# A change to a kernel

A Trainium2 kernel in raw Bass. Each change is traced through the code before it is run; then its result is given, and at the end why.

## The inputs

The reference program's inputs, by name, type and shape:

~~~text
x: float32 [625, 1024]
src: int32 [10625]
dst: int32 [10625]
edge_type_8: int32 [10625]
edge_weight: float32 [10625]
L0_gnn_W: float32 [1024, 1024]
L0_mix_Wq: float32 [1024, 1024]
L0_mix_Wk: float32 [1024, 1024]
L0_mix_Wv: float32 [1024, 1024]
L0_mix_proj: float32 [1024, 256]
L0_ffn_router_w: float32 [1024, 16]
L0_ffn_router_b: float32 [16]
L0_ffn_w_gate: float32 [16, 1024, 1408]
L0_ffn_w_up: float32 [16, 1024, 1408]
L0_ffn_w_down: float32 [16, 1408, 1024]
L0_ffn_sw_gate: float32 [1024, 1408]
L0_ffn_sw_up: float32 [1024, 1408]
L0_ffn_sw_down: float32 [1408, 1024]
L1_gnn_weight: float32 [8, 1024, 1024]
L1_gnn_root: float32 [1024, 1024]
L1_gnn_bias: float32 [1024]
L1_gnn_w_gate: float32 [2048, 1024]
L1_gnn_b_gate: float32 [1024]
L1_mix_Wqkv: float32 [1024, 3072]
L1_mix_bqkv: float32 [3072]
L1_mix_Wout: float32 [1024, 1024]
L1_mix_bout: float32 [1024]
L1_mix_omega: float32 [64, 256]
L1_ffn_w_router: float32 [1024, 8]
L1_ffn_w1: float32 [8, 1024, 64]
L1_ffn_w3: float32 [8, 1024, 64]
L1_ffn_w2: float32 [8, 64, 1024]
L1_ffn_ws1: float32 [1024, 64]
L1_ffn_ws3: float32 [1024, 64]
L1_ffn_ws2: float32 [64, 1024]
~~~

## The kernel

This version passes the check below. Parts that the changes do not touch are left out, as marked.

~~~python
import concourse.bass as bass
from concourse import mybir
ALU = mybir.AluOpType
ACT = mybir.ActivationFunctionType
F32 = mybir.dt.float32
F32R = mybir.dt.float32r
BF16 = mybir.dt.bfloat16
I32 = mybir.dt.int32
U32 = mybir.dt.uint32
U16 = mybir.dt.uint16
I16 = mybir.dt.int16
AX = mybir.AxisListType.X
N, D, T, TP = 625, 1024, 5, 125
# ... lines 14 to 50 left out
    def wait_ge(self, sig, *key):
        v = sig.n if not key else sig.at.get(key[0], 0) if self.counting else sig.at[key[0]]
        if v > self.had.get(sig.name, 0):
            self.e.wait_ge(sig.sem, v)
            self.had[sig.name] = v
# ... lines 56 to 89 left out
    def before(self, key, i=None):
# ... lines 91 to 157 left out
def ts(e, out, x, s1, s2, op0, op1=None):
    return e.tensor_scalar(out, x, s1, s2, op0) if op1 is None else e.tensor_scalar(out, x, s1, s2, op0, op1)
def stt(e, out, x, s, y, op0, op1):
    return e.scalar_tensor_tensor(out=out, in0=x, scalar=s, in1=y, op0=op0, op1=op1)
def lo_of(e, lo, src, hi):
    return e.tensor_tensor(lo, src, hi.bitcast(F32), ALU.subtract)
# ... lines 164 to 169 left out
class Program:
# ... lines 171 to 194 left out
    def memory(self, nc):
# ... lines 196 to 254 left out
        for i, n in enumerate(("s1", "s2")):
# ... lines 256 to 259 left out
        for i, n in enumerate(("s3", "s4")):
# ... lines 261 to 288 left out
        at("xn", R1, 5120)
# ... lines 290 to 404 left out
    def s(self, name):
        if name not in self.sigs:
            self.sigs[name] = Sig(self.nc, name)
        return self.sigs[name]
    def landed(self, name):
        name = "landed_" + RAWS.get(name, name)
        if name not in self.sigs:
            self.sigs[name] = Sig(self.nc, name, 16)
        return self.sigs[name]
    def weights(self):
# ... lines 415 to 433 left out
        def unit(i, region):
# ... lines 435 to 437 left out
            elif kind == "up":
# ... lines 439 to 576 left out
    def sync(self, e):
# ... lines 578 to 585 left out
        for c in self.W.all:
# ... lines 587 to 600 left out
            elif c.region == 1 and c.raw in ("er0", "er1"):
                q.wait_ge(self.s("aggregated"), T - 1)
            elif c.region == 1:
                q.wait_ge(self.s("product"), self.last0)
                q.wait_ge(*self.low(self.last0))
            elif c.region == 2:
                q.wait_ge(*self.low(self.last1))
            elif c.region == 3:
# ... lines 609 to 630 left out
    def a_place(self, q, c):
        if c.over:
            q.wait_ge(self.s("product"), c.over.key)
        elif c.key in (("rw1", 0), ("zgate", 1, 0, 3)):
            q.wait_ge(self.s("x_with"), ("bg", T - 1))
        elif c.key == ("w1", 0):
            q.wait_ge(self.s("summed"), (NW - 1, 1))
        elif c.region == 3:
            q.wait_ge(self.s("product"), ("block", 7, {"ws0": 4, "ws1": 12}[c.slot]))
        elif c.region == 1 and c.slot != "es2":
            q.wait_ge(self.s("x_plus_xn"), T - 1)
            q.wait_ge(self.landed("placed"), 2 * T - 1)
        elif c.region and c.slot:
# ... lines 644 to 688 left out
    def t_nat(self, q, name, h, nk, lhs, ready=None, more=(), slot=None, last=None):
# ... lines 690 to 695 left out
        for i in range((nk + 1) // 2):
# ... lines 697 to 702 left out
            for at, (j, t) in enumerate(steps):
# ... lines 704 to 713 left out
                elif at == len(steps) - 1:
# ... lines 715 to 809 left out
        e, m, S = q.e, self.m, self.s("sorted")
# ... lines 811 to 865 left out
    def v_ends(self, q, name, nb, size, scan):
        e, m, ps, S = q.e, self.m, self.ps, self.s("sorted")
# ... lines 868 to 870 left out
        before, total = ps.one(b, TP, 0, nb), ps.one(b, TP, 64, nb)
# ... lines 872 to 881 left out
        tt(e, nch[:, 1:], end[:, 1:], end[:, 0:nb - 1], ALU.subtract).then_inc(*S.up())
        tt(e, base[:, 1:], base[:, 1:], had[:, 0:nb - 1], ALU.subtract).then_inc(*S.up())
# ... lines 884 to 892 left out
        tt(e, nch, end, nch, ALU.subtract).then_inc(*S.up())
# ... lines 894 to 899 left out
        e, S = q.e, self.s("sorted")
# ... lines 901 to 910 left out
        e, m, S = q.e, self.m, self.s("sorted")
# ... lines 912 to 923 left out
        e, S = q.e, self.s("sorted")
# ... lines 925 to 936 left out
        e, m, S = q.e, self.m, self.s("sorted")
# ... lines 938 to 987 left out
    def layernorm_of(self, L):
        return ([self.m["xn"][0:TP, t * D:(t + 1) * D] for t in range(T)] if L == 1 else
                [self.m[f"lnx{t}"][0:TP, :] for t in range(T)] if L in (0, 2) else [self.m[f"lnt{t}"][0:TP, :] for t in range(T)]), L == 0
    def T_free(self, q, L):
        if L == 1:
            q.wait_ge(self.s("aggregated"), T - 1)
        elif L == 2:
            q.wait_ge(self.s("product"), self.last1)
        elif L == 3:
# ... lines 997 to 1036 left out
    def v_layernorm(self, q, L):
        e, m, ps = q.e, self.m, self.ps
        buf, keep = self.layernorm_of(L)
        S = self.s("deviation")
# ... lines 1041 to 1065 left out
        def norm(t):
# ... lines 1067 to 1069 left out
            ts(e, buf[t], x[:, t, :], m["mv"][0:TP, 2 * t:2 * t + 1], rs[:, t:t + 1], ALU.subtract, ALU.mult).then_inc(*self.s("normalized").up((L, t)))
# ... lines 1071 to 1107 left out
        S = self.s("mix0_sums")
# ... lines 1109 to 1357 left out
    def p_adjacency(self, q):
# ... lines 1359 to 1362 left out
        for c in range(NW):
            if c > 11:
                q.wait_ge(self.s("sources_weighted"), ("low", c - 12))
            elif c > 6:
# ... lines 1367 to 1459 left out
    def v_route(self, q, R, step):
        e, m, ps, S = q.e, self.m, self.ps, self.s("routed")
# ... lines 1462 to 1479 left out
        if step == 2:
# ... lines 1481 to 1486 left out
            tt(e, lg, lg, wide(m5), ALU.subtract).then_inc(*S.up((R, "shifted")))
# ... lines 1488 to 1517 left out
        e, m, S = q.e, self.m, self.s("routed")
# ... lines 1519 to 1529 left out
    def v_places(self, q, step):
        e, m, ps, S = q.e, self.m, self.ps, self.s("routed")
# ... lines 1532 to 1541 left out
        if step == 7:
# ... lines 1543 to 1550 left out
            tt(e, sd, sg, sdp, ALU.subtract).then_inc(*S.up())
# ... lines 1552 to 1563 left out
        for t in {8: (0, 1), 9: (2, 3), 10: (4,)}.get(step, ()):
# ... lines 1565 to 1567 left out
            tt(e, self.x[:, c], self.x[:, c], m["xn"][0:TP, c], ALU.add).then_inc(*self.s("x_plus_xn").up(t))
# ... lines 1569 to 1573 left out
    def t_unit(self, q, i):
# ... lines 1575 to 1577 left out
        elif kind == "up":
# ... lines 1579 to 1584 left out
    def a_unit(self, q, i):
# ... lines 1586 to 1593 left out
        elif kind == "up":
# ... lines 1595 to 1602 left out
    def v_unit(self, q, i):
# ... lines 1604 to 1607 left out
        elif kind == "up":
# ... lines 1609 to 1856 left out
    def p_experts(self, q):
# ... lines 1858 to 1860 left out
        for i in range(2 * T):
            q.wait_ge(self.s("normalized"), (1, i // 2))
            to = bass.IndirectOffsetOnAxis(ap=m["sdi"][0:TP, i:i + 1].bitcast(U32), axis=0)
            e.indirect_dma_start(self.ei[:, :], to, m["xn"][0:TP, (i // 2) * D:(i // 2 + 1) * D], None).then_inc(*self.landed("placed").up(i))
# ... lines 1865 to 1882 left out
    def p_keep(self, q):
        for t in range(T):
            q.wait_ge(self.s("normalized"), (2, t))
            for f, g in shares(TP):
                q.e.dma_start(self.d_xn[f:g, t * D:(t + 1) * D], self.m[f"lnx{t}"][f:g, :]).then_inc(*self.landed("kept_rows").up(t))
# ... lines 1888 to 1930 left out
    def v_rows(self, q, c):
        m = self.m
        q.wait_ge(self.s("rows_high"), c)
        stt(q.e, m[f"gl{c % NR}"], m[f"gr{c % NR}"], m["gw"][:, c:c + 1], m[f"gh{c % NH}"].bitcast(F32), ALU.mult, ALU.subtract).then_inc(*self.s("rows_low").up(c))
# ... lines 1935 to 1946 left out
    def p_rows(self, q):
# ... lines 1948 to 1954 left out
        for c in range(NW):
            if c >= NR:
                q.wait_ge(self.s("summed"), (c - NR, 1))
            elif c > 1:
# ... lines 1959 to 2139 left out
    def a_z(self, q, nm, p):
# ... lines 2141 to 2150 left out
        else:
            q.wait_ge(self.landed("kept_rows"), T - 1)
            q.wait_ge(self.s("x_with"), "bout")
# ... lines 2154 to 2257 left out
    def v_attention(self, q):
# ... lines 2259 to 2263 left out
        q.wait_ge(self.landed("kept_rows"), T - 1)
        q.wait_ge(self.s("x_with"), "bout")
# ... lines 2266 to 2301 left out
    def part(self, kh, t):
        return lambda k: self.Tt(4 * kh + k, t)
# ... lines 2304 to 2306 left out
    def jobs(self, n):
        two_of = lambda g, lhs, start, tag=None: [(g, i, lhs(i), start, tag) for i in range(2)]
        return {"B11": two_of("Y", lambda i: self.part(0, i), True) + [("V", 0, self.part(0, 4), True, None)],
                "T1": two_of("Z", lambda i: self.mixed("s1", i), True),
                "T2": two_of("Y", lambda i: self.mixed("s2", i), False, "p1"),
                "B21": two_of("X", lambda i: self.part(1, i), True) + [("V", 0, self.part(1, 4), False, None)],
                "T3": two_of("Y", lambda i: self.mixed("s3", i), False, "u2") + [("V", 1, self.part(0, 4), True, None)],
                "B22": two_of("Z", lambda i: self.mixed("s4", i), False, "c22") + [("V", 1, self.mixed("s5", 0, TP), False, None)],
# ... lines 2315 to 2321 left out
    def t_blocks(self, q, r):
# ... lines 2323 to 2326 left out
        for s, (n, j) in enumerate(STEPS):
# ... lines 2328 to 2339 left out
            for x, k in steps:
                g, i, lhs, start, tag = jobs[x]
                if j == k == 0:
# ... lines 2343 to 2345 left out
                    elif tag:
# ... lines 2347 to 2352 left out
                elif last:
# ... lines 2354 to 2364 left out
    def a_relations(self, q):
# ... lines 2366 to 2375 left out
        for r in range(1, 8):
            for s in range(NSTEP):
                if s + 2 < NSTEP:
                    self.a_block_high(q, r, s + 2)
                elif r < 7:
                    self.a_block_high(q, r + 1, s + 2 - NSTEP)
                elif s == NSTEP - 2:
# ... lines 2383 to 2385 left out
                self.a_block_leaves(q, r, s)
    def a_mixed(self, q, n):
        q.wait_ge(self.s("mixed"), n)
        q.e.activation(self.m[f"s{n}_h"], self.m[f"s{n}"], ACT.Copy).then_inc(*self.s("high").up(("mixed", n)))
    def v_mixed(self, q, n):
        q.wait_ge(self.s("high"), ("mixed", n))
        if n < 3:
            q.wait_ge(self.s("mixed"), 2 * n)
        lo_of(q.e, self.m[f"s{n}_l"], self.m[f"s{n}"], self.m[f"s{n}_h"]).then_inc(*self.s("low").up(("mixed", n)))
    def a_block_high(self, q, r, s):
        n, j = STEPS[s]
        hi, src, _ = self.block(r, s)
        if n[0] == "B":
            q.wait_ge(self.landed(f"{n}_{j}"), r)
        else:
            q.wait_ge(self.s("block_mixed"), (r, n, j))
        over = self.before_block(r, s, 3)
        if over:
            q.wait_ge(self.s("product"), over)
        else:
            q.wait_ge(*((self.s("x_with"), ("xn", T - 1)), (self.s("x_with"), "bout"), (self.s("counted"), 0))[s])
        q.e.activation(hi, src, ACT.Copy).then_inc(*self.s("high").up(("block", r, s)))
    def v_block_low(self, q, r, s):
        hi, src, lo = self.block(r, s)
        q.wait_ge(self.s("high"), ("block", r, s))
        lo_of(q.e, lo, src, hi).then_inc(*self.s("low").up(("block", r, s)))
    def v_block_mixed(self, q, r, n, j):
        m = self.m
        x, y, op = {"T1": ("B12", "B11", ALU.subtract), "T2": ("B22", "T1", ALU.subtract), "T3": ("B12", "B22", ALU.subtract),
                    "T4": ("B21", "T2", ALU.subtract)}[n]
        if r > 1:
            q.wait_ge(self.s("product"), ("block", r - 1, STEPS.index((n, j))))
        elif n in ("T1", "T2") and (n, j) != ("T1", 0):
            q.wait_ge(self.s("product"), ("rel", 0, 1, {("T1", 1): 2, ("T2", 0): 2, ("T2", 1): 3}[n, j]))
        elif (n, j) == ("T4", 0):
            q.wait_ge(self.s("product"), ("rel", 0, 1, 3))
        for z in (x, y):
            if z[0] == "B":
                q.wait_ge(self.landed(f"{z}_{j}"), r)
            else:
                q.wait_ge(self.s("block_mixed"), (r, z, j))
        if n == "T3":
            q.wait_ge(self.s("block_mixed"), (r, "T1", j))
        tt(q.e, m[f"{n}_{j}"], m[f"{x}_{j}"], m[f"{y}_{j}"], op).then_inc(*self.s("block_mixed").up((r, n, j)))
    def y_at(self, h, t):
        return self.m["y"][0:TP, t * D + h * 512:t * D + (h + 1) * 512]
    def a_leave(self, q, h, t):
        q.wait_ge(self.s("product"), ("rel", 0, h, "t", t))
        q.e.activation(self.y_at(h, t), self.ps.one(self.ps.group["rel", 0, h][t], TP), ACT.Copy).then_inc(*self.ps.out(("rel", 0, h), t))
    def a_block_leaves(self, q, r, s):
        ps = self.ps
        copies = {1: ("Y", "p1", [(0, 0), (0, 1)]), 5: ("Y", "u2", [(1, 0), (1, 1)]), 8: ("Y", "u3", [(1, 2), (1, 3)]),
                  9: ("V", None, [(0, 4)]), 11: ("V", None, [(1, 4)]), 13: ("Y", "c21", [(0, 2), (0, 3)])}
        if s not in copies:
            return
        g, tag, places = copies[s]
        for x, (h, t) in enumerate(places):
            i = x if g == "Y" else h
            q.wait_ge(self.s("product"), ("block", r, s, x if g == "Y" else 2))
            q.wait_ge(self.landed(f"y_{t}"), r - 1)
            q.e.activation(self.y_at(h, t), ps.one(ps.group[g, r][i], TP), ACT.Copy).then_inc(*ps.out((g, r), i, tag))
    def v_block_leaves(self, q, r, s):
        ps = self.ps
        sums = {8: ("Z", "c22", "u3", 3, [(1, 2), (1, 3)]), 9: ("X", None, "p1", 9, [(0, 0), (0, 1)]), 11: ("Z", "c12", "u2", 11, [(1, 0), (1, 1)])}
        if s not in sums:
            return
        g, tag, had, step, places = sums[s]
        for i, (h, t) in enumerate(places):
            q.wait_ge(self.s("product"), ("block", r, step, i))
            q.wait_ge(*ps.done(("Y", r), i, had))
            y = self.y_at(h, t)
            tt(q.e, y, ps.one(ps.group[g, r][i], TP), y, ALU.add).then_inc(*ps.out((g, r), i, tag))
    def v_relations(self, q):
        for h in range(2):
            for i in range(4):
                self.v_low(q, ("rel", 0, h, i))
                if h == 0:
                    self.v_edges(q, i)
                    if i > 1:
                        self.v_add(q, 2 * (i - 2))
# ... lines 2466 to 2490 stand in the diff
        self.v_block_mixed(q, 1, "T1", 1)
        self.v_block_low(q, 1, 1)
        self.v_mixed(q, 2)
        for j in range(2):
            self.v_block_mixed(q, 1, "T2", j)
        for r in range(1, 8):
            for s in range(NSTEP):
                if s + 2 < NSTEP:
                    self.v_block_low(q, r, s + 2)
                elif r < 7:
                    self.v_block_low(q, r + 1, s + 2 - NSTEP)
                elif s == NSTEP - 2:
                    self.v_low(q, ("qkv", 8), 1)
                self.v_block_leaves(q, r, s)
                if s < 2:
                    self.v_block_mixed(q, r, "T4", s)
                if s == 0:
                    for j in range(2):
                        self.v_block_mixed(q, r, "T3", j)
                if r == 1 and s in (1, 3, 4):
                    self.v_mixed(q, {1: 3, 3: 4, 4: 5}[s])
                if r == 1 and s > 4 and s % 2:
                    self.v_counts(q, (s - 5) // 2)
                if s > 9 and r < 7:
                    self.v_block_mixed(q, r + 1, *(("T1", 0), ("T1", 1), ("T2", 0), ("T2", 1))[s - 10])
        self.v_weights(q)
        q.e.memset(self.m["sd"][:, 0:1], 1.0).then_inc(*self.s("row_weights").up())
        q.e.tensor_scalar(self.m["gtl"], self.m["gtl"], -1.0, None, ALU.mult).then_inc(*self.s("row_weights").up(1))
    def v_edges(self, q, step):
        e, m = q.e, self.m
        seb = m["seb"].rearrange("p (c f) -> p c f", f=4)
        S = self.s("edge_columns")
        if step == 0:
            q.wait_ge(self.landed("edges_again"), 0)
            ts(e, m["gidx"], seb[:, :, 0], 0.0, None, ALU.max).then_inc(*S.up())
            ts(e, m["gdst"], seb[:, :, 2], 0.0, None, ALU.max).then_inc(*S.up("indices"))
            e.tensor_copy(m["gtl"], seb[:, :, 1]).then_inc(*S.up("targets"))
            tt(e, m["ohr"].rearrange("p (c r) -> p c r", r=8), self.iota[:, 0:8].unsqueeze(1).to_broadcast([128, NW, 8]),
               seb[:, :, 3].unsqueeze(2).to_broadcast([128, NW, 8]), ALU.is_equal).then_inc(*S.up("relations"))
            q.wait_ge(S, "targets")
        n = NCB // 2
        a = step % 2 * n
        tt(e, m[f"csel{step // 2}"].rearrange("p (c n) -> p c n", c=NCB)[:, a:a + n, :], self.iota[:, 0:128].unsqueeze(1).to_broadcast([128, n, 128]),
           m["gtl"][:, step * n:(step + 1) * n].unsqueeze(2).to_broadcast([128, n, 128]), ALU.is_equal).then_inc(*self.s("count_targets").up(step))
    def v_counted(self, q):
        ps = self.ps
        q.wait_ge(self.s("counted"), 0)
        for i in range(2):
            q.e.tensor_copy(self.m["cs"][0:TP, i * NCB * 8:(i + 1) * NCB * 8], ps.one(ps.group["cnt"][i], TP, 0, NCB * 8)).then_inc(*ps.out("cnt", i))
    def v_counts(self, q, t):
        e, m, ps = q.e, self.m, self.ps
        S = self.s("counts")
        cs, ct, inv = m["cs"][0:TP, :], m["ct"][0:TP, :], m["inv"][0:TP, :]
        for i in range(2):
            q.wait_ge(*ps.done("cnt", i))
        by = lambda z: z.rearrange("p (g k) -> p g k", g=NG)
        q.wait_ge(S)
        stt(e, by(ct), m["gblk"][0:TP, :].unsqueeze(2).to_broadcast([TP, NG, GC * 8]), float(t), by(cs), ALU.is_equal, ALU.mult).then_inc(*S.up())
        q.wait_ge(S)
        e.tensor_reduce(inv[:, t * 8:(t + 1) * 8], ct.rearrange("p (c r) -> p r c", r=8), AX, ALU.add).then_inc(*S.up())
        if t == T - 1:
            q.wait_ge(S)
            ts(e, inv, inv, 1.0, None, ALU.max).then_inc(*S.up())
            q.wait_ge(S)
            e.reciprocal(inv, inv).then_inc(*S.up("inv"))
    def v_weights(self, q):
        e, m = q.e, self.m
        by = lambda n: m[n].rearrange("p (c r) -> p c r", r=8)
        q.wait_ge(self.landed("row_weights"), NW - 1)
        tt(e, by("wrow"), by("wrow"), by("ohr"), ALU.mult).then_inc(*self.s("row_weights").up())
        q.wait_ge(self.s("row_weights"))
        e.tensor_reduce(m["gw"], by("wrow"), AX, ALU.add).then_inc(*self.s("row_weights").up(0))
    def p_relations(self, q):
        e, m = q.e, self.m
        q.wait_ge(self.landed("edges"), EC - 1)
# ... lines 2566 to 2571 stand in the diff
        for c in range(NW):
            g = 28 + 2 * c // 3
# ... lines 2574 to 2591 stand in the diff
            q.wait_ge(*self.ps.done(("ln", 2, T - 1), kh, "low"))
        tt(q.e, z, h0, h1, ALU.add).then_inc(*S.up())
        for i, x in enumerate((l0, l1)):
            q.wait_ge(S)
            tt(q.e, z, z, x, ALU.add).then_inc(*S.up(*([5] if i else [])))
    def v_add(self, q, n):
        t = n // 2
        x = rows(self.x, T)[:, t, :]
        if n % 2:
            q.wait_ge(self.landed("row"), "bout")
            q.wait_ge(self.s("x_with"), ("xn", t))
            tt(q.e, x, x, self.m["row"][0:TP, :], ALU.add).then_inc(*self.s("x_with").up(*(["bout"] if t == T - 1 else [])))
        else:
            tt(q.e, x, x, self.m[f"lnx{t}"][0:TP, :], ALU.add).then_inc(*self.s("x_with").up(("xn", t)))
    def a_window(self, q):
        ahead = 2
        for b, key, slot in self.blocks():
            for i in range(10):
                if i == 1:
                    self.a_high(q, key)
                if b == 0 and i > 1:
                    self.a_part(q, i - 2)
                c = self.summed_at.get(slot + i)
                if c == 0:
                    for j in range(ahead):
                        self.a_rows(q, j)
                if c is not None and c + ahead < NW:
                    self.a_rows(q, c + ahead)
                if b >= 18 and i == 9:
                    for t in self.blocks_of_u(b - 16):
                        self.a_turned_u(q, t)
    def v_window(self, q):
        ps = self.ps
        ahead = 2
        self.ud = self.landed("bias_of_u"), 0
        for b, key, slot in self.blocks():
            for i in range(10):
                c = self.summed_at.get(slot + i)
                if i == 2:
                    self.v_low(q, key)
                if b == 0 and i > 1:
                    self.v_part(q, i - 2)
                if c == 0:
                    for j in range(ahead):
                        self.v_rows(q, j)
                if c is not None and c % GC == GC - 1:
                    self.v_sum(q, c // GC)
                if c is not None and c + ahead < NW:
                    self.v_rows(q, c + ahead)
                if b in (3, 7) and i % 2:
                    self.v_root(q, b // 4, i // 2)
                if b in (11, 15) and i % 2:
                    q.wait_ge(self.s("x_with"), "bout")
                    self.v_add_x1(q, ("Wout", (b - 11) // 4), (b - 11) // 4, i // 2)
                if b >= 18 and i == 9:
                    for t in self.blocks_of_u(b - 16):
                        self.v_turned_u(q, t)
            if b == 15:
                self.xd = ps.done(("Wout", 1), T - 1)
    def v_root(self, q, h, t):
        u = self.m["ua"][0:TP, t * D + h * 512:t * D + (h + 1) * 512]
        q.wait_ge(self.s("product"), ("root", h, "t", t))
        q.wait_ge(*self.ud)
        tt(q.e, u, self.ps.one(self.ps.group["root", h][t], TP), u, ALU.add).then_inc(*self.ps.out(("root", h), t))
        self.ud = self.ps.done(("root", h), t)
    def t_gate(self, q):
        ps = self.ps
        for h in range(2):
            group = ("z", h)
            if not h:
                ps.held, ps.next = set(range(8)) - set(self.slot_banks), self.slot_banks[0]
            bs = ps.take(group, T)
            ps.held = set(bs)
            for part in (1, 0):
                for i in range(4):
                    if h and not part and i > 1:
                        if i == 2:
                            self.t_gate_end(q, bs)
                        continue
                    key = ("zgate", h, part, i)
                    hi, lo = self.t_chunk(q, key)
                    first, last = part == 1 and i == 0, part == 0 and i == 3
                    for at, (j, t) in enumerate([(j, t) for j in range(2) for t in range(T)] if not last else [(j, t) for t in range(T) for j in range(2)]):
# ... lines 2675 to 2685 left out
                        elif not last and at == 2 * T - 1:
# ... lines 2687 to 2726 left out
    def v_turned_u(self, q, t):
# ... lines 2728 to 2739 left out
        tt(e, u, u, m["xnk"][0:TP, t * D:(t + 1) * D], ALU.subtract).then_inc(*self.s("tanh_less_x").up(t))
# ... lines 2741 to 2748 left out
    def v_gate(self, q):
        e, m, ps = q.e, self.m, self.ps
        for h in range(2):
# ... lines 2752 to 2756 left out
            for t in range(T):
# ... lines 2758 to 2763 left out
                q.wait_ge(self.s("x_with"), ("bg", t))
# ... lines 2765 to 2772 left out
    def p_gate(self, q):
# ... lines 2774 to 2776 left out
        for t in range(T):
            q.wait_ge(self.s("tanh_less_x"), t)
            if t:
                q.wait_ge(self.s("x_with"), ("bg", t - 1))
            tt(e, tb, m["ua"][0:TP, t * D:(t + 1) * D], m["row"][0:TP, :], ALU.mult).then_inc(*self.s("bias_times").up(t))
            q.wait_ge(self.s("bias_times"), t)
            q.wait_ge(self.s("x_with"))
            tt(e, rows(self.x, T)[:, t, :], rows(self.x, T)[:, t, :], tb, ALU.add).then_inc(*self.s("x_with").up(("bg", t)))
# ... lines 2785 to 2886 left out
        e, m, S = q.e, self.m, self.s("routed")
# ... lines 2888 to 2956 left out
~~~

## The check

Each version is built for the chip and then run in the instruction-level simulator with its race detector on. The run must end, and the outputs must be finite and agree with the reference within bounds. A version can fail by a data race, a semaphore race, a deadlock, NaN or inf, wrong values, a read of memory that it has not written, or a refusal by the build. The simulator fills memory that was never written with NaN and refuses most reads of bytes that still belong to an earlier tile.

## Change 1, to the kernel above

~~~diff
--- before.py
+++ after.py
@@ -2466,25 +2466,13 @@
                 elif i == 0:
                     for t in range(2, T):
                         self.v_add(q, 2 * t)
-                    self.v_halves(q, "s2", 0, 0)
-                    self.v_halves(q, "s1", 0, 2)
-                elif i == 1:
-                    q.wait_ge(self.landed("kept_rows"), T - 1)
-                    q.wait_ge(self.s("x_with"), ("xn", T - 1))
-                    self.v_halves(q, "s4", 1, 2)
-                    self.v_mix(q, "s3", "s1", "s2", ALU.subtract)
-                    self.v_mix(q, "s1", "s1", "s4", ALU.add)
-                    self.v_mix(q, "s2", "s1", "s2", ALU.subtract)
                 elif i == 2:
                     self.v_counted(q)
-                    self.v_halves(q, "s4", 1, 0)
-                    self.v_mix(q, "s4", "s4", "s2", ALU.subtract)
                     for t in range(3):
                         self.v_add(q, 2 * t + 1)
-                else:
+                elif i == 3:
                     for t in range(3, T):
                         self.v_add(q, 2 * t + 1)
-                    self.v_last(q)
         self.v_block_mixed(q, 1, "T1", 0)
         self.v_mixed(q, 1)
         self.v_block_low(q, 1, 0)
@@ -2566,6 +2554,17 @@
         e.dma_start(m["seb"], self.d_edges.rearrange("(p c) f -> p (c f)", p=128)).then_inc(*self.landed("edges_again").up(0))
         for f, g in shares(TP):
             e.dma_start(m["row"][f:g, :], self.a["brow"][1, f:g, :]).then_inc(*self.landed("row").up("bout"))
+        self.p_halves(q, "s2", 0, 0)
+        self.p_halves(q, "s1", 0, 2)
+        q.wait_ge(self.landed("kept_rows"), T - 1)
+        q.wait_ge(self.s("x_with"), ("xn", T - 1))
+        self.p_halves(q, "s4", 1, 2)
+        self.p_mix(q, "s3", "s1", "s2", ALU.subtract)
+        self.p_mix(q, "s1", "s1", "s4", ALU.add)
+        self.p_mix(q, "s2", "s1", "s2", ALU.subtract)
+        self.p_halves(q, "s4", 1, 0)
+        self.p_mix(q, "s4", "s4", "s2", ALU.subtract)
+        self.p_last(q)
         q.wait_ge(self.s("counts"), "inv")
         e.dma_start(self.d_inv.rearrange("(t p) r -> p t r", p=TP), m["inv"][0:TP, :].rearrange("p (t r) -> p t r", r=8)).then_inc(*self.landed("inverses").up(0))
         q.wait_ge(self.landed("inverses"), 0)
@@ -2574,18 +2573,18 @@
             q.wait_ge(self.s("low"), ("block", g // NSTEP + 1, g % NSTEP))
             of = bass.IndirectOffsetOnAxis(ap=m["gdst"][:, c:c + 1].bitcast(U32), axis=0)
             e.indirect_dma_start(m["wrow"][:, c * 8:(c + 1) * 8], None, self.d_inv[:, :], of).then_inc(*self.landed("row_weights").up(c))
-    def v_halves(self, q, n, kh, t):
+    def p_halves(self, q, n, kh, t):
         S = self.s("mixed")
         h, l = (self.m["T_" + j].rearrange("p (k n) -> p k n", k=KD)[:, 4 * kh:4 * kh + 4, t * TP:(t + 2) * TP].bitcast(F32) for j in "hl")
         for u in range(t, t + 2):
             q.wait_ge(*self.ps.done(("ln", 2, u), kh, "low"))
         q.wait_ge(S)
         tt(q.e, self.m[n].rearrange("p (k n) -> p k n", k=4), h, l, ALU.add).then_inc(*S.up())
-    def v_mix(self, q, n, x, y, op):
+    def p_mix(self, q, n, x, y, op):
         S = self.s("mixed")
         q.wait_ge(S)
         tt(q.e, self.m[n], self.m[x], self.m[y], op).then_inc(*S.up(int(n[1])))
-    def v_last(self, q):
+    def p_last(self, q):
         S, z = self.s("mixed"), self.m["s5"].rearrange("p (k n) -> p k n", k=4)
         (h0, l0), (h1, l1) = ([self.m["T_" + j].rearrange("p (k n) -> p k n", k=KD)[:, 4 * kh:4 * kh + 4, 4 * TP:N].bitcast(F32) for j in "hl"] for kh in range(2))
         for kh in range(2):
~~~

### Trace

1. The diff, hunk by hunk.
- `v_relations`, second half pass (h = 1): the `v_halves`, `v_mix` and `v_last` calls leave the Vector queue, and with them the waits on `kept_rows`, `("xn", T - 1)`, `("ln", 2, u)` "low" and `mixed`. `else` becomes `elif i == 3`.
- `p_relations`: the same calls, in the same order, stand on Pool after the `row` load and before `q.wait_ge(self.s("counts"), "inv")`. Buffers touched: `T_h`, `T_l` (read), `s1` to `s5` (written); semaphore `mixed`.
- The three helpers are renamed `p_`; their printed bodies stay the same.

2. Is each call still made exactly once? The old Vector order was s2(0,0), s1(0,2), two waits, s4(1,2), s3 = s1-s2, s1 = s1+s4, s2 = s1-s2, s4(1,0), s4 = s4-s2, last. The Pool list is identical. The inner loop is `for i in range(4)`, so `elif i == 3` takes the same single trip as `else`; the remaining bias adds for t = 3, 4 stay. The values computed are unchanged.

3. Are the operands legal on Pool? Operands are `T_h` and `T_l` bitcast to F32, and `s1` to `s5`, all in `self.m`. PSUM appears only through `ps.done`, a wait, not an operand. The slices are [TP, ...]-like views with k = 4 and 250 columns for the halves, 125 for the last. `p_gate` already does fp32 tensor_tensor adds on Pool. The Trainium skill's GPSIMD page forbids PSUM operands, and none is used.

4. Same-engine ordering on Pool. That skill page also warns that consecutive Pool instructions do not order the Q7 cores. Each `p_halves` and `p_mix` does `q.wait_ge(S)` before its instruction; with `mixed` raised only by these calls and `p_last` in the printed code, the values run 0, 1, 2, ... In-place `s1 = s1 + s4` therefore begins after s3 = s1-s2 has completed, and `s2 = s1 - s2` after the new s1. In `p_last` the first add has no `q.wait_ge(S)` on a visible line before it, but it writes `s5` from `T_h`; the two following adds read `s5` and both wait. That holds.

5. Producers of `T_h` and `T_l`. `q.wait_ge(*self.ps.done(("ln", 2, u), kh, "low"))` goes along with each `p_halves`: u = 0,1 then 2,3 with kh = 0, then 2,3 and 0,1 with kh = 1. The last column block waits through `("ln", 2, T - 1)` for both kh. "low" is the wait the old code used for both halves, now executed on the new reader's queue, so the read does not depend on Vector program order.

6. Consumers. `a_mixed` waits on `mixed` n, then writes `s{n}_h`. `v_mixed` waits on `high` ("mixed", n), which follows `mixed` n. Could `s1_l` overwrite s1 while Pool still reads it? `if n < 3: q.wait_ge(self.s("mixed"), 2 * n)` asks key 2 for n = 1 and key 4 for n = 2: s2 = s1-s2 is the last reader of s1, and s4 = s4-s2 the last reader of s2. s3, s4 and s5 are read by no later mix after their keyed increment. On Vector those waits were already implied by the chain in the last helper; across engines they now do real work.

7. Does anything deadlock? Pool now waits on `kept_rows` and `("xn", T - 1)` before `counts`/"inv". In the passing version Vector waited on `kept_rows` before `v_counts`, and Pool waited on "inv"; so `kept_rows` cannot be issued on Pool behind that "inv" wait. `("xn", 4)` comes from `v_add(q, 8)` at h = 1, i = 0, and before it Vector needs `edges_again` from Pool, issued ahead of the halves. `v_add` with odd n needs `row` "bout", also issued ahead. `v_mixed(1)` and `(2)` need the Pool list, which needs nothing later from Vector; "inv" is raised at r = 1, s = 13, after `v_mixed(5)`. No cycle appears.

8. Waits lost from Vector. `kept_rows`: later uses such as `v_attention` state `q.wait_ge(self.landed("kept_rows"), T - 1)` themselves. `("xn", t)`: odd `v_add` states it. The "low" waits guard reads that left with them. The uncertain writer is `v_block_mixed(q, 1, "T1", 0)`: for r = 1 it has no product wait, only `landed` B12_0 and B11_0. If `T1_0` lay over kept rows, the removed wait had covered it. The placement of `T1_0` and the load conditions are left out, so this cannot be closed or turned into a fault.

9. Memory under `s1` and `s2`. Previously these were written after Vector's adds and `v_edges` steps in program order; now Pool may write them once the "ln" waits pass. `s4` and `s3` come after the `kept_rows` and "xn" waits, which moved too, so any overlay on the `lnx` rows is guarded. What `s1` and `s2` cover is in left-out lines; no printed line shows a reader still open there.

10. Overwriting of `T_h` and `T_l` later. Layer 3 is gated by left-out lines of `T_free`; the relation products consume s5 through `high` and `low` ("mixed", 5), and key 5 is the last increment of the Pool list, so anything behind those products is behind Pool's reads.

11. Weighing. No fault is certain. The riskiest new access is Pool's read of s1 and s2 beside Vector's low parts, closed by `q.wait_ge(self.s("mixed"), 2 * n)`. The residual risk is a data race through a hidden overlay of `T1_0`, `s1` or `s2`. The forecast is that the version passes.

Verdict before the run: it passes the check (chance of passing: 75 in 100).

### Result

The version passed the check. It also gave the right result on a Trainium2 chip.

## Why change 1 passed

A near version failed with a data race:

~~~text
RaceCondition: Single-core race (core 0)
READ(x_55) without proper synchronization with prior op WRITE(x_55) which is DVE instruction #1199, but this READ is only synchronized with DVE instructions through #1197.
Prior Instruction I-22153 : DVE TensorTensor wait:S[x_with]>=4 out=[dt.float32@x_55_set+3072:[[5120, 125], [1, 1024]]] in=[dt.float32@x_55_set+3072:[[5120, 125], [1, 1024]], dt.float32@row_321_set:[[1024, 125], [1, 1024]]] op=AluOpType.add  update:S[x_with]++1
[cut]
~~~

From that version to this one:

~~~diff
--- before.py
+++ after.py
@@ -2471,5 +2471,5 @@
                     for t in range(3):
                         self.v_add(q, 2 * t + 1)
-                else:
+                elif i == 3:
                     for t in range(3, T):
                         self.v_add(q, 2 * t + 1)
~~~

The easiest place to break is the branch chain of `v_relations` at h = 1. Deleting the `elif i == 1` branch leaves i = 1 without a branch of its own, so a bare `else:` would take i = 1 as well as i = 3. The line `elif i == 3:` keeps the bias adds of t = 3 and 4 to one trip.

The near version differs only in that line. Its adds run twice, which would also add the bias twice. The message names `I-22153`, a DVE add of `row` into `x` at +3072, which is 3 × 1024, so t = 3, with `S[x_with]>=4`. That matches `("xn", 3)`, the fourth increment, and the trip at i = 1.

The reader is cut. Likely it is the second add of t = 3, at i = 3: `v_add` waits only on the `row` load and `("xn", t)`, both of which `had` already covers, so nothing orders it behind the first bias add.

The rule that decides is the one in the message: a READ needs proper synchronization with the prior DVE WRITE of the same bytes, on the same engine too; the Trainium skill's page on VectorE says of two consecutive DVE ops that the DRAIN does not make a same-engine read-after-write safe. The message reports the same lack of order.

For the moved work, each `p_halves` and `p_mix` waits on `mixed`, and `v_mixed` waits on key 2n for n = 1 and 2. No printed line shows what `T1_0`, `s1` and `s2` overlay.

The trace in hindsight. The forecast was right. Step 2 holds the deciding line, noting that `elif i == 3` takes a single trip. It compares with the old `else`, though, and never says that a bare `else` would now catch i = 1 too; step 11 ranks another access as riskiest.

Step 3 is false in "The slices are [TP, ...]-like views": the code keeps every partition with `[:, 4 * kh:4 * kh + 4, t * TP:(t + 2) * TP]`, and TP cuts only the column dimension, 250 columns, or 125 in `p_last`.

Steps 8, 9 and part of 10 rested on left-out lines. The result settles their doubts about overlays and later overwriting for this build: no race was reported, and the chip's result was right.

To carry over. When a branch is removed from an if/elif chain inside a loop, list which loop values now fall into a trailing `else`; an in-place add that runs twice also lacks a wait on its own first write if it waits only on an older key.
